# A change to a kernel

A Trainium2 kernel in raw Bass. Each change is traced through the code before it is run; then its result is given, and at the end why.

## The inputs

From the reference program:

~~~python
kernel_name = 'mk_early_fusion_d1_tok_img1024_r4_8d2848'
~~~

The reference program's inputs, by name, type and shape:

~~~text
x: float32 [16, 3, 96, 96]
txt: float32 [16, 128, 256]
L0_tok_W: float32 [768, 256]
L0_tok_b: float32 [256]
L0_tok_cls_token: float32 [1, 1, 256]
L0_attn_W_qkv: float32 [768, 256]
L0_attn_W_o: float32 [256, 256]
L0_ffn_router_w: float32 [256, 8]
L0_ffn_w1: float32 [8, 256, 1024]
L0_ffn_b1: float32 [8, 1024]
L0_ffn_w2: float32 [8, 1024, 256]
L0_ffn_b2: float32 [8, 256]
L0_ffn_gamma: float32 [8, 256]
L0_ffn_beta: float32 [8, 256]
~~~

## The kernel

This version passes the check below. Parts that the changes do not touch are left out, as marked.

~~~python
from contextlib import ExitStack
import numpy as np
import concourse.bass as bass
from concourse import mybir
F32 = mybir.dt.float32
F16 = mybir.dt.float16
BF16 = mybir.dt.bfloat16
I32 = mybir.dt.int32
U32 = mybir.dt.uint32
ALU = mybir.AluOpType
ACT = mybir.ActivationFunctionType
AX = mybir.AxisListType
P = 128
NB, CH, IMG, PATCH = 16, 3, 96, 16
# ... lines 15 to 17 left out
D = 256
KD = D // P
TXT = 128
S = 1 + NPATCH + TXT
SR = S + 1
TAIL = S - P
HEAD = 1 + NPATCH
NH, DK = 16, 16
PAIRS = NH // 2
E, FF = 8, 1024
KF = FF // P
N = NB * S
# ... lines 30 to 36 stand in the diff
LN1_EPS = 1e-5
MOE_EPS = 1e-6
MSCALE = 16.0
TAIL_UNITS = [(0, 3, 3), (6, 1, 1)]
ST_UNITS = [(0, 3), (3, 3), (6, 2)]
SLOT = 64
def wait_apart(eng, sem, value, stood):
    if not isinstance(value, int):
        value = eng.to_reg(value)
    eng.wait_ge(stood, 1)
    eng.wait_ge(sem, value)
class Chain:
    def __init__(self, eng, sem, base, stood=None):
        self.eng, self.sem, self.base, self.stood, self.n = eng, sem, base, stood, 0
    def __call__(self, ins, alone=False):
# ... lines 52 to 57 left out
def stage_attention(nc, a, wts):
    W1H, W1L, W2H, W2L = wts
    with ExitStack() as ctx:
        sb = lambda n, s, d: ctx.enter_context(nc.sbuf_tensor(n, s, d))
        ps = lambda n, s, d=F32: ctx.enter_context(nc.psum_tensor(n, s, d))
        sem = lambda n: ctx.enter_context(nc.semaphore(n))
# ... lines 64 to 73 left out
        wq_h = sb("wq_h", [P, KD, 3 * D], F16)
        wq_l = sb("wq_l", [P, KD, 3 * D], F16)
        wo_h = sb("wo_h", [P, KD, D], F16)
        wo_l = sb("wo_l", [P, KD, D], F16)
        rw = sb("rw", [P, KD, E], F32)
        mhalf = sb("mhalf", [P, 2, 1], F32)
# ... lines 80 to 85 left out
        xh = sb("xh", [P, KD, 2 * P], F16)
        xl = sb("xl", [P, KD, 2 * P], F16)
# ... lines 88 to 93 left out
        QA = sb("QA", [P, 2, PAIRS, SR], F16)
# ... lines 95 to 101 left out
        PH = sb("PH", [P, 2, PAIRS, S], F16)
        PL = PT[:, :, :, :].rearrange("p a j t -> p (a j t)").bitcast(F16)\
# ... lines 104 to 109 left out
        ohl = sb("ohl", [P, 2, KD, 2 * P], F16)
        oh, ol = ohl[:, 0], ohl[:, 1]
        x2T = ohl[:, :, :, :].rearrange("p a k t -> p (a k t)").bitcast(F32).rearrange("p (k t) -> p k t", k=KD)
# ... lines 113 to 160 left out
        def await_(eng, name, value):
            if isinstance(value, int) and value <= 0:
                return
            eng.wait_ge(s[name], value)
# ... lines 165 to 177 left out
        def _(sp):
# ... lines 179 to 185 left out
            def load_rows(dst, b, landed):
                sp.dma_start(dst[0:1, 0, :], a["cls"].rearrange("a b d -> (a b) d")).then_inc(landed, 16)
                sp.dma_start(dst[1:HEAD, 0, :], a["pe_rows"][bass.ds(b * NPATCH, NPATCH), :]).then_inc(landed, 16)
                sp.dma_start(dst[HEAD:P, 0, :], txt[bass.ds(b * TXT, P - HEAD), :]).then_inc(landed, 16)
                sp.dma_start(dst[0:TAIL, 1, :], txt[bass.ds(b * TXT + P - HEAD, TAIL), :]).then_inc(landed, 16)
            def load_w1(b):
                sp.dma_start(stg[:, :].rearrange("p (a f) -> p a f", a=1),
                             a["w1"].rearrange("e (k p) f -> p (e k) f", p=P)[:, bass.ds(b, 1), :]).then_inc(s["wst"], 16)
            def load_w2(b):
                sp.dma_start(stg[:, :].rearrange("p (a f) -> p a f", a=4),
                             a["w2"].rearrange("e (k p) f -> p (e k) f", p=P)[:, bass.ds(b * 4, 4), :]).then_inc(s["wst"], 16)
            def move_maxima(b, par):
                sp.wait_ge(s["mt_ok"], 2 * b + 2)
                rows = QA[48:113:64, par]
                sp.dma_start(rows[:, :, 0:P], mT_m[:, :]).then_inc(s["mrow"], 16)
# ... lines 201 to 204 left out
            def store_h2(b):
                sp.wait_ge(s["h2_ok"], b + 1)
                sp.dma_start(a["out"][bass.ds(b * S, P), :], HR[:, 0, :]).then_inc(s["h2_out"], 16)
                sp.dma_start(a["out"][bass.ds(b * S + P, TAIL), :], HR[0:TAIL, 1, :]).then_inc(s["h2_out"], 16)
# ... lines 209 to 215 left out
            def one(b, par):
                if there(b + 1):
                    await_(sp, "xn_ok", b + 1)
                    load_rows(H, b + 1, s["h_in"])
                if there(b) and there(b - 1):
                    await_(sp, "wlo", 2 * b)
# ... lines 222 to 224 left out
                if there(b - 2):
                    normed, stored = b - 2, 32 * (b - 2)
                    if not isinstance(b, int):
                        normed, stored = sp.to_reg(normed), sp.to_reg(stored)
                    await_(sp, "x2_ok", normed)
                    await_(sp, "h2_out", stored)
                    load_rows(HR, b - 2, s["hr_in"])
                if there(b):
                    await_(sp, "wlo", 2 * b + 1)
# ... lines 234 to 239 left out
        def _(pool):
# ... lines 241 to 255 left out
            def rsqrt(ve, rs, done, wanted, b):
                pool.wait_ge(s[wanted], b + 1)
                nc.gpsimd.tensor_tensor(rs[:, :, :], ve[:, :, :], mhalf[:, :, :], ALU.pow).then_inc(s[done], 1)
            def rope(b):
                pool.wait_ge(s["rt_ok"], 3 * b + 3)
                await_(pool, "hi_ok", 4 * b)
                nc.gpsimd.tensor_tensor(rt1[:, :, :], rt1[:, :, :], rt2[:, :, :], ALU.add).then_inc(s["rope_ok"], 1)
            def lows(b):
                pool.wait_ge(s["hi_ok"], 4 * b + 4)
                r = rt1[:, :, :].rearrange("p a (q h d) -> p a q h d", q=2, h=NH)
                for q, slot in ((0, 2), (1, 1)):
                    nc.gpsimd.tensor_tensor(blk[:, :, q, :, slot * DK:(slot + 1) * DK], r[:, :, q],
                                            blk[:, :, q, :, 0:DK], ALU.subtract).then_inc(s["lo_ok"], 1)
# ... lines 269 to 280 left out
            def weights_low(b):
                pool.wait_ge(s["ph_ok"], 3 * b + 2)
                nc.gpsimd.tensor_tensor(PL[:, 1], PT[:, 1], PH[:, 1], ALU.subtract).then_inc(s["pl_odd_ok"], 1)
                pool.wait_ge(s["ph_ok"], 3 * b + 3)
                nc.gpsimd.tensor_tensor(PLt[0:TAIL], PTt[0:TAIL], PHt[0:TAIL], ALU.subtract).then_inc(s["pl_odd_ok"], 1)
            def gates(b):
                pool.wait_ge(s["ed_ok"], b + 1)
                await_(pool, "scattered", 64 * b)
                nc.gpsimd.tensor_tensor(e1[:, :, :], ed[:, :, :], consts[:, 0:1].rearrange("p (o a) -> p o a", o=1).to_broadcast([P, 2, 1]),
                                        ALU.add).then_inc(s["gate_step"], 1)
                pool.wait_ge(s["gate_step"], 4 * b + 1)
                nc.gpsimd.tensor_tensor(XR[:, :, 0, D:D + 1], e1[:, :, :],
                                        consts[:, 1:2].rearrange("p (o a) -> p o a", o=1).to_broadcast([P, 2, 1]),
                                        ALU.pow).then_inc(s["gate_step"], 1)
                pool.wait_ge(s["gate_step"], 4 * b + 2)
                nc.gpsimd.tensor_tensor(XR[:, :, 1, D:D + 1], XR[:, :, 0, D:D + 1], ed[:, :, :], ALU.mult).then_inc(s["gate_step"], 1)
                step = consts[:, 2:3].rearrange("p (o a) -> p o a", o=1).to_broadcast([P, 2, 2])
                nc.gpsimd.tensor_tensor(dest[:, :, :], dest[:, :, :], step, ALU.add).then_inc(s["gate_step"], 1)
                pool.wait_ge(s["gate_step"], 4 * b + 4)
                nc.gpsimd.tensor_tensor(XR[:, :, :, D + 1:D + 2].rearrange("p a c o -> p a (c o)"), dest[:, :, :],
                                        consts[:, 3:4].rearrange("p (o a) -> p o a", o=1).to_broadcast([P, 2, 2]), ALU.add).then_inc(s["row_ok"], 1)
# ... lines 302 to 331 left out
        def _(act):
            act.dma_start(pw, a["tok_w"].rearrange("(k p) d -> p k d", p=P)).then_inc(s["tokw_in"], 16)
            act.dma_start(pb, a["tok_b"].rearrange("(a d) -> a d", a=1).to_broadcast([P, D])).then_inc(s["tokb_in"], 16)
# ... lines 335 to 337 left out
            nc.scalar.activation(wq_h[:, :, :], wq32, ACT.Copy, scale=WSCALE).then_inc(s["wcv"], 1)
            nc.scalar.activation(wo_h[:, :, :], wo32, ACT.Copy, scale=WSCALE).then_inc(s["wcv"], 1)
            act.wait_ge(s["cleared"], 1)
            act.wait_ge(s["wcv"], 4)
            def x_high(b):
                act.wait_ge(s["xT_ps"], b + 1)
                nc.scalar.activation(xh[:, :, :], A6[:, :].rearrange("p (k t) -> p k t", k=KD), ACT.Copy).then_inc(s["xh_ok"], 1)
            def v_copy(b, par):
                act.wait_ge(s["v_ps"], b + 1)
                await_(act, "pv_ps", b - 1)
                nc.scalar.activation(VH[:, par, :, :, 0:DK], A6[:, :].rearrange("p (a h d) -> p a h d", a=2, h=NH),
                                     ACT.Copy, scale=VSCALE / WSCALE).then_inc(s["v_ok"], 1)
            def highs(b):
                act.wait_ge(s["rope_ok"], b + 1)
                await_(act, "qa_ps", 4 * b)
                r = rt1[:, :, :].rearrange("p a (q h d) -> p a q h d", q=2, h=NH)
                for q, slot in ((0, 0), (1, 0), (0, 1), (1, 2)):
                    nc.scalar.activation(blk[:, :, q, :, slot * DK:(slot + 1) * DK], r[:, :, q], ACT.Copy).then_inc(s["hi_ok"], 1)
            def qa_evac(b, par, q):
                for u in range(2):
                    act.wait_ge(s["qa_ps"], 4 * b + 2 * q + u + 1)
                    await_(act, "st_ps", 8 * (b - 1))
                    src = AQ[:, u, :].bitcast(F16)[:, 0:4 * SR].rearrange("p (j t) -> p j t", j=4)[:, :, 0:S]
                    nc.scalar.activation((QA, KA)[q][:, par, 4 * u:4 * u + 4, 0:S], src, ACT.Copy).then_inc(s["qa_ev"], 1)
            def exps(b):
                await_(act, "pv_ps", b)
# ... lines 364 to 377 left out
            def weights_high(b):
                for odd in range(2):
                    act.wait_ge(s["sel_ok"], 7 * b + 5 + odd)
                    nc.scalar.activation(PH[:, odd], PT[:, odd], ACT.Copy).then_inc(s["ph_ok"], 1)
                act.wait_ge(s["sel_ok"], 7 * b + 7)
                nc.scalar.activation(PHt[0:TAIL], PTt[0:TAIL], ACT.Copy).then_inc(s["ph_ok"], 1)
            def w_high(b, which):
                act.wait_ge(s["wst"], 32 * b + 16 * which + 16)
                n, high = ((1, W1H), (4, W2H))[which]
                nc.scalar.activation(high[:, bass.ds(b * n, n), :], stg[:, :].rearrange("p (a f) -> p a f", a=n),
                                     ACT.Copy, scale=WSCALE).then_inc(s["whi"], 1)
            def o_high(b):
                act.wait_ge(s["ot_ps"], b + 1)
                nc.scalar.activation(oh, A7[:, :].rearrange("p (k t) -> p k t", k=KD), ACT.Copy).then_inc(s["oh_ok"], 1)
            def x2_turned(b):
                act.wait_ge(s["x2t_ps"], b + 1)
                nc.scalar.activation(x2T, A7[:, :].rearrange("p (k t) -> p k t", k=KD), ACT.Copy).then_inc(s["x2t_ok"], 1)
            def x2_copy(b):
                act.wait_ge(s["x2_ok"], b + 1)
                nc.scalar.activation(XR[:, :, 1, 0:D], XR[:, :, 0, 0:D], ACT.Copy).then_inc(s["x2b_ok"], 1)
            def logits_copy(b):
                act.wait_ge(s["lg_ps"], b + 1)
                nc.scalar.activation(lg[:, :, :], A7[:, 0:2 * E].rearrange("p (a e) -> p a e", a=2), ACT.Copy).then_inc(s["lgc_ok"], 1)
# ... lines 401 to 431 left out
        def _(dve):
            dve.wait_ge(s["wcv"], 2)
            nc.vector.scalar_tensor_tensor(out=wq_l[:, :, :], in0=wq32, scalar=WSCALE, in1=wq_h[:, :, :],
                                           op0=ALU.mult, op1=ALU.subtract).then_inc(s["wcv"], 1)
            nc.vector.scalar_tensor_tensor(out=wo_l[:, :, :], in0=wo32, scalar=WSCALE, in1=wo_h[:, :, :],
                                           op0=ALU.mult, op1=ALU.subtract).then_inc(s["wcv"], 1)
            dve.wait_ge(s["tokb_in"], 16)
            for t, (r0, n) in enumerate(tok_tiles):
                dve.wait_ge(s["emb_mm"], t + 1)
                nc.vector.tensor_tensor(emb[0:n, t, :], acc[t][0:n, :], pb[0:n, :], ALU.add).then_inc(s["emb_ok"], 1)
# ... lines 442 to 461 left out
            def norm1_apply(b):
                await_(dve, "rope_ok", b)
                dve.wait_ge(s["rs1_ok"], b + 1)
                normed(H, mv1, rs1, xn).then_inc(s["xn_ok"], 1)
            def x_low(b):
                dve.wait_ge(s["xh_ok"], b + 1)
                nc.vector.tensor_tensor(xl[:, :, :], A6[:, :].rearrange("p (k t) -> p k t", k=KD), xh[:, :, :],
                                        ALU.subtract).then_inc(s["xl_ok"], 1)
            def rotate(b):
                dve.wait_ge(s["qk_ps"], 2 * b + 2)
                await_(dve, "lo_ok", 2 * b)
# ... lines 473 to 478 left out
                nc.vector.tensor_tensor(rt1[:, :, :].rearrange("p a (h n) -> p a h n", n=DK),
                                        AQ[:, :, :].rearrange("p a (h n) -> p a h n", n=DK), cs, ALU.mult).then_inc(s["rt_ok"], 1)
                for even in range(2):
                    nc.vector.tensor_tensor(heads(rt2[:, :, :])[:, :, :, :, even], heads(AQ[:, :, :])[:, :, :, :, 1 - even],
                                            table(sinT, even), ALU.mult).then_inc(s["rt_ok"], 1)
            def maxima(b):
                u = 0
                for r in range(2):
                    for odd in range(2):
                        u += 1
                        dve.wait_ge(s["s_ps"], 8 * b + u)
                        nc.vector.tensor_reduce(mx_m[:, odd, 4 * r:4 * r + 4],
                                                AS[odd][:, :].rearrange("p (j t) -> p j t", j=4), AX.X, ALU.max).then_inc(s["s_max"], 1)
                for c0, (a0, n, gap) in zip((0, 6), TAIL_UNITS):
                    for odd in range(2):
                        u += 1
                        dve.wait_ge(s["s_ps"], 8 * b + u)
                        nc.vector.tensor_reduce(mx_t[:, c0 + odd * n:c0 + odd * n + n],
                                                AS[odd][:, 0:n * S].rearrange("p (j t) -> p j t", j=n), AX.X, ALU.max).then_inc(s["s_max"], 1)
            def weights_low(b):
                dve.wait_ge(s["ph_ok"], 3 * b + 1)
                nc.vector.tensor_tensor(PL[:, 0], PT[:, 0], PH[:, 0], ALU.subtract).then_inc(s["pl_ok"], 1)
            def v_low(b, par):
                dve.wait_ge(s["v_ok"], b + 1)
                nc.vector.scalar_tensor_tensor(out=VL[:, par, :, :, 0:DK], in0=A6[:, :].rearrange("p (a h d) -> p a h d", a=2, h=NH),
                                               scalar=VSCALE / WSCALE, in1=VH[:, par, :, :, 0:DK],
                                               op0=ALU.mult, op1=ALU.subtract).then_inc(s["vl_ok"], 1)
            def maxima_turned(b):
                dve.wait_ge(s["mt_ps"], b + 1)
                nc.vector.tensor_scalar(mT_m[:, :], AS[0][0:2 * PAIRS, 0:P], -1.0 / MSCALE, None, ALU.mult).then_inc(s["mt_ok"], 1)
                nc.vector.tensor_scalar(mT_t[:, :], AS[0][0:8, P:2 * P], -1.0 / MSCALE, None, ALU.mult).then_inc(s["mt_ok"], 1)
            def w_low(b, which):
                dve.wait_ge(s["whi"], 2 * b + which + 1)
                n, high, low = ((1, W1H, W1L), (4, W2H, W2L))[which]
                nc.vector.scalar_tensor_tensor(out=low[:, bass.ds(b * n, n), :], in0=stg[:, :].rearrange("p (a f) -> p a f", a=n),
                                               scalar=WSCALE, in1=high[:, bass.ds(b * n, n), :],
                                               op0=ALU.mult, op1=ALU.subtract).then_inc(s["wlo"], 1)
            RS = 11
            def o_norm(b):
                dve.wait_ge(s["pv_ps"], b + 1)
                await_(dve, "ot_ps", b)
# ... lines 520 to 523 left out
                for half, n in ((0, P), (1, TAIL)):
                    nc.vector.tensor_tensor(On[0:n, half, :].rearrange("p (h d) -> p h d", h=NH), sums[half][0:n, :, 0:DK],
                                            rec[0:n, half, :].rearrange("p (h a) -> p h a", a=1).to_broadcast([n, NH, DK]),
                                            ALU.mult).then_inc(s["on_ok"], 1)
            def o_low(b):
                dve.wait_ge(s["oh_ok"], b + 1)
                nc.vector.tensor_tensor(ol, A7[:, :].rearrange("p (k t) -> p k t", k=KD), oh,
                                        ALU.subtract).then_inc(s["ol_ok"], 1)
            def residual(b, link):
                dve.wait_ge(s["pj_ps"], b + 1)
                dve.wait_ge(s["hr_in"], 64 * b + 64)
                nc.vector.scalar_tensor_tensor(out=HR[:, :, :], in0=A7[:, :].rearrange("p (a t) -> p a t", a=2),
                                               scalar=1.0 / WSCALE, in1=HR[:, :, :], op0=ALU.mult, op1=ALU.add).then_inc(s["h2_ok"], 1)
                dve.wait_ge(s["h2_ok"], b + 1)
                stats(link, HR, st2, mv2, ve2).then_inc(s["ve2_ok"], 1)
            def norm2_apply(b):
                await_(dve, "scattered", 64 * b)
                dve.wait_ge(s["rs2_ok"], b + 1)
                normed(HR, mv2, rs2, XR[:, :, 0, 0:D]).then_inc(s["x2_ok"], 1)
            def choose(b, link):
# ... lines 544 to 550 left out
                nc.vector.tensor_tensor(df[:, :, :], m8[:, :, 1:2], m8[:, :, 0:1], ALU.subtract).then_inc(s["df_ok"], 1)
# ... lines 552 to 610 left out
        def _(pe):
            mm = nc.tensor.matmul
# ... lines 613 to 632 left out
            def x_turn(b):
                pe.wait_ge(s["xn_ok"], b + 1)
                await_(pe, "vl_ok", b)
                turn(A6, xn, "xT_ps")
            def project_qk(b, half):
                if half == 0:
                    pe.wait_ge(s["xl_ok"], b + 1)
                    await_(pe, "qa_ev", 4 * b)
# ... lines 641 to 665 left out
            def wait_bank(b, u):
                await_(pe, "s_max", 8 * b + (u - 2))
            def scores(b, par):
                pe.wait_ge(s["qa_ev"], 4 * b + 4)
                await_(pe, "mt_ok", 2 * b)
                u = 0
                for r in range(2):
                    for odd in range(2):
# ... lines 674 to 678 left out
                        rows = slice(64 * odd, 64 * odd + 64)
# ... lines 680 to 683 left out
                for a0, n, gap in TAIL_UNITS:
                    for odd in range(2):
# ... lines 686 to 690 left out
                        rows = slice(64 * odd, 64 * odd + 64)
# ... lines 692 to 701 left out
            def scores_turned(b, par, units):
                for u in units:
                    odd = u % 2
                    rows = slice(64 * odd, 64 * odd + 64)
                    if u >= 2:
                        wait_apart(pe, s["exp_ok"], 8 * b + u - 1, s["cleared"])
                    elif u == 0:
                        await_(pe, "on_ok", 4 * b)
# ... lines 710 to 720 left out
            def values(b, par):
                w = DK + 1
                pe.wait_ge(s["vl_ok"], b + 1)
                for odd in range(2):
                    pe.wait_ge(*((s["pl_ok"], b + 1), (s["pl_odd_ok"], 2 * b + 1))[odd])
                    for h in range(odd, NH, 2):
                        wh, wl = PH[:, odd, h // 2, 0:P], PL[:, odd, h // 2, 0:P]
# ... lines 728 to 731 left out
            def values_tail(b, par):
                w = DK + 1
                pe.wait_ge(s["pl_odd_ok"], 2 * b + 2)
                for h in range(NH):
                    odd, j = h % 2, h // 2
                    out = AT[1][0:TAIL, h * w:(h + 1) * w]
                    for n, wh, wl, half in ((P, PH[:, odd, j, P:S], PL[:, odd, j, P:S], 0),
                                            (TAIL, PHt[0:TAIL, odd, j, :], PLt[0:TAIL, odd, j, :], 1)):
                        mm(out, wh, VH[0:n, par, half, h, :], start=(half == 0), stop=False, skip_group_check=True)
                        mm(out, wh, VL[0:n, par, half, h, :], start=False, stop=False, skip_group_check=True)
                        ins = mm(out, wl, VH[0:n, par, half, h, :], start=False, stop=(half == 1), skip_group_check=True)
                ins.then_inc(s["pv_ps"], 1)
            def o_turn(b):
                pe.wait_ge(s["on_ok"], 4 * b + 4)
                await_(pe, "slot_ok", b)
                turn(A7, On, "ot_ps")
            def project(b):
                pe.wait_ge(s["ol_ok"], b + 1)
                for half in range(2):
                    for k in range(KD):
                        t = slice(half * P, half * P + P)
                        ins = three(A7[:, half * D:(half + 1) * D], oh[:, k, t], ol[:, k, t], wo_h[:, k, :], wo_l[:, k, :],
                                    k == 0, k == KD - 1)
# ... lines 755 to 758 left out
            def logits(b):
                pe.wait_ge(s["x2t_ok"], b + 1)
                for half in range(2):
                    for k in range(KD):
                        ins = mm(A7[:, half * E:(half + 1) * E], x2T[:, k, half * P:(half + 1) * P], rw[:, k, :],
                                 start=(k == 0), stop=(k == KD - 1))
                ins.then_inc(s["lg_ps"], 1)
            def ranks(b):
                pe.wait_ge(s["cnt_ok"], b + 1)
                for half in range(2):
                    out = A7[:, 32 + half * E:32 + (half + 1) * E]
                    mm(out, upper[:, :], cnt[:, half, :], start=True, stop=False)
                    ins = mm(out, ones_b[:, 0:1].to_broadcast([P, P]), runb[:, half, :], start=False, stop=True)
# ... lines 772 to 811 left out
RING = 4
FB = 2
def stage_experts(nc, a, wts):
    W1H, W1L, W2H, W2L = wts
    with ExitStack() as ctx:
        sb = lambda n, s, d: ctx.enter_context(nc.sbuf_tensor(n, s, d))
        sem = lambda n: ctx.enter_context(nc.semaphore(n))
        ident = sb("ident2", [P, P], F32)
        ones = sb("ones2", [P, P], F32)
        gam = sb("gam", [P, E, D], F32)
        bet = sb("bet", [P, E, D], F32)
# ... lines 823 to 834 stand in the diff
        zf = sb("zf", [1, E], F32)
        table = sb("table", [1, 2 * TILES], I32)
        ends = sb("ends", [1, E], I32)
        X = sb("X", [P, RING, 2, XROW], F32)
        gd = sb("gd", [P, RING, 2, 2], F32)
        xh = sb("xh2", [P, 2, KD, TR], F16)
        xl = sb("xl2", [P, 2, KD, TR], F16)
        hf = sb("hf", [P, KF, TR], F32)
        hh = sb("hh", [P, 2, KF, TR], F16)
        hl = sb("hl", [P, 2, KF, TR], F16)
        xb = sb("xb", [P, 2, 2, D], F32)
        r = sb("r", [P, 2, D], F32)
        st = sb("st", [P, 2, 6], F32)
        mv = sb("mv", [P, 2, 2], F32)
        rs = sb("rs", [P, 2, 1], F32)
        rg = sb("rg", [P, 2, 1], F32)
        ve = sb("ve", [P, 2, 1], F32)
        mhalf = sb("mhalf2", [P, 2, 1], F32)
        nrm = sb("nrm", [P, 2, D], F32)
        y = sb("y", [P, 2, 2, D], F32)
        du = sb("du", [P, 2, 2, 1], U32)
        XT = [ctx.enter_context(nc.psum_tensor(f"XT{i}", [P, KD, TR], F32)) for i in range(2)]
        HP = [ctx.enter_context(nc.psum_tensor(f"HP{i}", [P, FB, TR], F32)) for i in range(KF // FB)]
        OP = [ctx.enter_context(nc.psum_tensor(f"OP{i}", [P, 2, D], F32)) for i in range(2)]
        names = ("ve_ok rs_ok half_ok c_in params_in ends_ok tab tot_ps pad_ok pads xt_ps xh_ok xl_ok gd_ok h_ps h_ok hh_ok hl_ok o_ps xb_ok r_ok "
                 "setup_step norm_step2 nrm_ok scaled_ok y_ok y_out").split()
        s = {n: sem(n) for n in names}
        x_in = [sem(f"x_in_{i}") for i in range(RING)]
        block = ctx.enter_context(nc.Block())
# ... lines 864 to 870 stand in the diff
            for t in range(fours * RING, TILES + 3):
# ... lines 872 to 877 stand in the diff
            eng.wait_ge(sem_, value)
        def expert_of(eng, t):
            return eng.value_load(table[0:1, bass.ds(t, 1)], min_val=0, max_val=E - 1)
        def x_arrived(eng, t, c):
            eng.wait_ge(x_in[c], 16 * (t // RING + 1) if isinstance(t, int) else (t + (RING - c)) * (16 // RING))
        def two_halves(rows):
            return rows.rearrange("(h p) c -> p h c", p=P)
        pads = pad[:, :].rearrange("p (h c) -> p h c", h=2)
        def store_pads(eng, experts):
            for e in experts:
                z = eng.value_load(ends[0:1, e:e + 1], min_val=0, max_val=E * REG - TR)
                eng.dma_start(two_halves(a["slots"][bass.ds(z, TR), :]), pads).then_inc(s["pads"], 16)
        @block.sync
        def _(sp):
            for dst, n in ((tc_, "tile_c"), (ident, "ident"), (b1s, "b1_t"), (pad, "pad")):
                sp.dma_start(dst[:, :], a[n]).then_inc(s["c_in"], 16)
            sp.wait_ge(s["c_in"], 16 * 4)
            sp.dma_start(two_halves(a["slots"][E * REG:E * REG + TR, :]), pads).then_inc(s["pads"], 16)
            sp.wait_ge(s["ends_ok"], 1)
            store_pads(sp, range(E // 2))
            sp.wait_ge(s["tab"], 1)
            sp.wait_ge(s["pads"], 16 * (E + 1))
            def load(t, c):
                row = sp.value_load(table[0:1, bass.ds(t + TILES, 1)], min_val=0, max_val=E * REG)
                free = t - (RING - 1)
                if not isinstance(t, int):
                    free = sp.to_reg(free)
# ... lines 905 to 911 stand in the diff
            rounds(sp, one)
        @block.tensor
        def _(pe):
            mm = nc.tensor.matmul
            pe.wait_ge(s["pad_ok"], 1)
            mm(XT[0][:, 0, 0:E], ones[:, :], a["total"][:, :], start=True, stop=True).then_inc(s["tot_ps"], 1)
            pe.wait_ge(s["c_in"], 16 * 4)
            pe.wait_ge(s["tab"], 1)
            def turn(t, c):
# ... lines 921 to 931 stand in the diff
                    for f in range(FB):
                        for k in range(KD):
# ... lines 934 to 948 stand in the diff
                            pe.wait_ge(s["hl_ok"], (KF // FB) * t + f // FB + 1)
                        wh = W2H[:, :, :].rearrange("p a f -> p (a f)")[:, bass.ds(e * (KF * D) + f * D, D)]
                        wl = W2L[:, :, :].rearrange("p a f -> p (a f)")[:, bass.ds(e * (KF * D) + f * D, D)]
                        mm(OP[par][:, half, :], hh[:, par, f, rows], wh, start=(f == 0), stop=False)
                        mm(OP[par][:, half, :], hh[:, par, f, rows], wl, start=False, stop=False)
                        ins = mm(OP[par][:, half, :], hl[:, par, f, rows], wh, start=False, stop=(f == KF - 1))
                ins.then_inc(s["o_ps"], 1)
            turn(0, 0)
            expert = {}
            def one(t, c):
                before = (c - 1) % RING
# ... lines 960 to 963 left out
                if there(t) and there(t + 1):
                    turn(t + 1, (c + 1) % RING)
# ... lines 966 to 970 left out
        @block.scalar
        def _(act):
            act.wait_ge(s["c_in"], 16 * 4)
            act.wait_ge(s["ends_ok"], 1)
            store_pads(act, range(E // 2, E))
            for dst, n in ((b2s, "b2"), (gam, "gamma"), (bet, "beta")):
                act.dma_start(dst[:, :, :].rearrange("p e d -> p (e d)"),
                              a[n].rearrange("(o e) d -> o (e d)", o=1).to_broadcast([P, E * D])).then_inc(s["params_in"], 16)
            act.wait_ge(s["tab"], 1)
# ... lines 980 to 992 stand in the diff
                if bank == 0:
# ... lines 994 to 1000 stand in the diff
                    x_high(t + 1, (c + 1) % RING)
                if there(t):
                    e = expert_of(act, t)
                    for bank in range(KF // FB):
                        gelu(t, c, bank, e)
                        gelu_high(t, c, bank)
            rounds(act, one)
        @block.vector
        def _(dve):
            link = Chain(dve, s["setup_step"], 0)
            nc.vector.memset(ones[:, :], 1.0).then_inc(s["pad_ok"], 1)
# ... lines 1012 to 1037 stand in the diff
            link(ins)
            link(nc.vector.tensor_scalar(tf[:, 2, :], tf[:, 2, :], -float(E * REG), float(E * REG), ALU.mult, ALU.add))
            link(nc.vector.tensor_tensor(tf[:, 1, :], tf[:, 1, :], tf[:, 2, :], ALU.add))
            nc.vector.tensor_copy(table[:, :], tf[:, 0:2, :].rearrange("o a t -> o (a t)")).then_inc(s["tab"], 1)
# ... lines 1042 to 1085 stand in the diff
                ins.then_inc(s["y_ok"], 1)
            dve.wait_ge(s["params_in"], 16 * 3)
            x_low(0, 0)
            def one(t, c):
                link = Chain(dve, s["norm_step2"], (t - 2) * CH, s["tab"])
                c2 = (c - 2) % RING
                if there(t) and there(t + 1):
                    x_low(t + 1, (c + 1) % RING)
                if there(t - 2):
# ... lines 1095 to 1098 left out
                    normed(t - 2, c2, link)
                if there(t):
                    gelu_low(t, c, (2, 3))
                if there(t - 2):
                    shifted(t - 2, c2)
            rounds(dve, one)
        @block.gpsimd
        def _(pool):
            nc.gpsimd.memset(mhalf[:, :, :], -0.5).then_inc(s["half_ok"], 1)
# ... lines 1108 to 1136 stand in the diff
                if there(t - 2):
                    rsqrt(t - 2)
                if there(t - 3):
                    scatter(t - 3, (c - 3) % RING)
# ... lines 1141 to 1147 stand in the diff
        with ExitStack() as w:
            sb = lambda n, s: w.enter_context(nc.sbuf_tensor(n, s, F16))
            wts = (sb("W1H", [P, E * KD, FF]), sb("W1L", [P, E * KD, FF]),
                   sb("W2H", [P, E * KF, D]), sb("W2L", [P, E * KF, D]))
            stage_attention(nc, a, wts)
            stage_experts(nc, a, wts)
def constants():
    def bf16_bits(v):
        return (np.ascontiguousarray(v, dtype=np.float32).view(np.uint32) >> 16).astype(np.uint16)
    c = {}
    c["ident"] = np.eye(P, dtype=np.float32)
    c["ident_h"] = np.eye(P, dtype=np.float16)
    c["ident_b"] = bf16_bits(np.eye(P))
    q = np.arange(P)
    m = np.where(q[None, :] > q[:, None], np.float32(NEG), np.float32(0))
    c["mask_m"] = bf16_bits(m)
    mt = np.zeros((P, S), np.float32)
# ... lines 1165 to 1168 left out
    inv = (np.float32(10000.0) ** (np.arange(0, DK, 2, dtype=np.float32) / np.float32(DK))).astype(np.float32)
    ang = (np.arange(S, dtype=np.float32)[:, None] / inv[None, :]).astype(np.float32)
    cos, sin = np.cos(ang).astype(np.float32), np.sin(ang).astype(np.float32)
    ct = np.zeros((P, 2, DK // 2, 2), np.float32)
    st = np.zeros_like(ct)
    for half, n in ((0, P), (1, TAIL)):
# ... lines 1175 to 1178 left out
    c["cosT"] = (ct / np.float32(WSCALE)).reshape(P, 2, DK)
    c["sinT"] = (st / np.float32(WSCALE)).reshape(P, 2, DK)
    c["upper"] = bf16_bits(np.triu(np.ones((P, P), np.float32), 1))
    c["ones_b"] = bf16_bits(np.ones((P, 2)))
    r = np.zeros((P, 24), np.float32)
    r[:, 0:E] = np.arange(E)
    r[:, 8:16] = np.arange(E) * REG
    r[TAIL:, 17] = 100.0
    for half in range(2):
        for k in range(2):
            r[:, 18 + 2 * half + k] = half * P + q - S
    c["route_c"] = r
    pad = np.zeros((P, 2, XROW), np.float32)
# ... lines 1192 to 1200 stand in the diff
    import numpy as _np
    import concourse.bacc as _bacc
    from concourse import mybir as _mybir
    from concourse.bass_utils import run_bass_kernel_spmd as _run
    g = {k: _np.asarray(v) for k, v in inputs.items()}
    x = g["x"].reshape(NB, CH, GRID, PATCH, GRID, PATCH)
    arrays = {
        "patch_t": x.transpose(1, 3, 5, 0, 2, 4).reshape(CH * PATCH * PATCH, NB * NPATCH),
        "txt": g["txt"], "tok_w": g["L0_tok_W"], "tok_b": g["L0_tok_b"], "cls": g["L0_tok_cls_token"],
        "wqkv_t": g["L0_attn_W_qkv"].T, "wo_t": g["L0_attn_W_o"].T, "router": g["L0_ffn_router_w"],
        "w1": g["L0_ffn_w1"], "w2": g["L0_ffn_w2"], "b2": g["L0_ffn_b2"],
        "b1_t": g["L0_ffn_b1"].reshape(E, KF, P).transpose(2, 0, 1).reshape(P, E * KF),
# ... lines 1213 to 1218 left out
    a["out"] = nc.dram_tensor("out_0", (N + TR, D), _mybir.dt.float32, kind="ExternalOutput").ap()
    a["pe_rows"] = nc.dram_tensor("pe_rows", (NB * NPATCH, D), _mybir.dt.float32).ap()
    a["slots"] = nc.dram_tensor("slots", (E * REG + TR, XROW), _mybir.dt.float32).ap()
    build(nc, a)
    r = _run(nc, [{"in_" + n: v for n, v in arrays.items()}], core_ids=[0])
    return r.results[0]["out_0"][:N].reshape(NB, S, D)
~~~

## The check

Each version is built for the chip and then run in the instruction-level simulator with its race detector on. The run must end, and the outputs must be finite and agree with the reference within bounds. A version can fail by a data race, a semaphore race, a deadlock, NaN or inf, wrong values, a read of memory that it has not written, or a refusal by the build. The simulator fills memory that was never written with NaN and refuses most reads of bytes that still belong to an earlier tile. The race detector takes semaphore waits and drains, with what follows from them, as order. Queue order serves between TensorE's matmuls and transposes, except in the row-tile case below; on another engine it does not order a compute instruction's write after an earlier compute instruction's read, whatever the distance. It also counts as data races, when nothing orders them, two engines on one PSUM bank and 32-partition quadrant, reads included; two matmuls from different row tiles of one tiling mode into one bank and quadrant; and two Pool instructions in which different Q7 cores both read or both write the same 16 partitions, the cores being counted from each operand's start partition. A wait on an engine's compute instruction covers its earlier compute instructions. Most reads of SBUF or PSUM bytes last written under another tensor's name are refused, padding included.

## Change 1, to the kernel above

~~~diff
--- before.py
+++ after.py
@@ -30,7 +30,10 @@
 TR = 2 * P
 REG = N + TR
 XROW = D + 2
-TILES = (2 * N + E * (TR - 1)) // TR
+UNITS = (2 * N + E * (P - 1)) // P
+NS = E + 1
+NP = (UNITS - E) // 2
+TILES = NP + NS
 WSCALE = 64.0
 VSCALE = 8.0
 NEG = -1.0e30
@@ -823,12 +826,13 @@
         b2s = sb("b2s", [P, E, D], F32)
         b1s = sb("b1s", [P, E * KF], F32)
         pad = sb("pad", [P, 2 * XROW], F32)
-        tc_ = sb("tc_", [1, TILES * E + E], F32)
+        tc_ = sb("tc_", [1, TILES * E + E + TILES], F32)
         ctot = sb("ctot", [P, E], F32)
-        ni = sb("ni", [1, 2, E], I32)
-        ntf = sb("ntf", [1, E], F32)
-        cum = sb("cum", [1, 4, 2 * E], F32)
-        gap = sb("gap", [1, E], F32)
+        ni = sb("ni", [1, 3, E], I32)
+        ntf = sb("ntf", [1, 2, E], F32)
+        cum = sb("cum", [1, 2, 4, 2 * E], F32)
+        took = sb("took", [1, 3, 2 * E], F32)
+        gap = sb("gap", [1, 2, E], F32)
         ge = sb("ge", [1, TILES, E], F32)
         gp = sb("gp", [1, TILES, E], F32)
         tf = sb("tf", [1, 3, TILES], F32)
@@ -864,7 +868,7 @@
         def rounds(eng, one):
             for t in range(RING):
                 one(t, t)
-            fours = (TILES - 1) // RING
+            fours = (NP - 1) // RING
             with eng.Fori(1, fours) as g:
                 for c in range(RING):
                     one(g * RING + c, c)
@@ -872,6 +876,10 @@
                 one(t, t % RING)
         def there(t):
             return not isinstance(t, int) or 0 <= t < TILES
+        def halves(t):
+            return 2 if not isinstance(t, int) or t < NP else 1
+        def stored(t):
+            return 32 * t if not isinstance(t, int) or t <= NP else 16 * (t + NP)
         def await_(eng, sem_, value):
             if isinstance(value, int) and value <= 0:
                 return
@@ -905,7 +913,8 @@
                 await_(sp, s["xt_ps"], free)
                 await_(sp, s["gd_ok"], free)
                 await_(sp, s["xb_ok"], free)
-                sp.dma_start(X[:, c], two_halves(a["slots"][bass.ds(row, TR), :])).then_inc(x_in[c], 16)
+                nh = halves(t)
+                sp.dma_start(X[:, c, 0:nh], two_halves(a["slots"][bass.ds(row, nh * P), :])).then_inc(x_in[c], 16)
             def one(t, c):
                 if there(t):
                     load(t, c)
@@ -921,11 +930,11 @@
                 x_arrived(pe, t, c)
                 await_(pe, s["xl_ok"], t - 1)
                 for k in range(KD):
-                    for half in range(2):
+                    for half in range(halves(t)):
                         ins = nc.tensor.transpose(XT[c % 2][:, k, half * P:(half + 1) * P], X[:, c, half, k * P:(k + 1) * P], ident[:, :])
                 ins.then_inc(s["xt_ps"], 1)
             def up(t, c, e):
-                par = c % 2
+                par, n = c % 2, halves(t) * P
                 pe.wait_ge(s["xl_ok"], t + 1)
                 for bank in range(KF // FB):
                     await_(pe, s["h_ok"], (t - 1) * (KF // FB) + bank + 1)
@@ -934,15 +943,15 @@
                             off = k * FF + (bank * FB + f) * P
                             wh = W1H[:, :, :].rearrange("p a f -> p (a f)")[:, bass.ds(e * (KD * FF) + off, P)]
                             wl = W1L[:, :, :].rearrange("p a f -> p (a f)")[:, bass.ds(e * (KD * FF) + off, P)]
-                            out = HP[bank][:, f, :]
-                            mm(out, wh, xh[:, par, k, :], start=(k == 0), stop=False)
-                            mm(out, wh, xl[:, par, k, :], start=False, stop=False)
-                            ins = mm(out, wl, xh[:, par, k, :], start=False, stop=(k == KD - 1))
+                            out = HP[bank][:, f, 0:n]
+                            mm(out, wh, xh[:, par, k, 0:n], start=(k == 0), stop=False)
+                            mm(out, wh, xl[:, par, k, 0:n], start=False, stop=False)
+                            ins = mm(out, wl, xh[:, par, k, 0:n], start=False, stop=(k == KD - 1))
                     ins.then_inc(s["h_ps"], 1)
             def down(t, c, e):
                 par = c % 2
                 await_(pe, s["r_ok"], t - 1)
-                for half in range(2):
+                for half in range(halves(t)):
                     rows = slice(half * P, (half + 1) * P)
                     for f in range(KF):
                         if half == 0 and f % FB == 0:
@@ -980,13 +989,14 @@
             def x_high(t, c):
                 act.wait_ge(s["xt_ps"], t + 1)
                 await_(act, s["h_ps"], (KF // FB) * (t - 1))
-                nc.scalar.activation(xh[:, c % 2], XT[c % 2][:, :, :], ACT.Copy).then_inc(s["xh_ok"], 1)
+                n = halves(t) * P
+                nc.scalar.activation(xh[:, c % 2, :, 0:n], XT[c % 2][:, :, 0:n], ACT.Copy).then_inc(s["xh_ok"], 1)
             def gelu(t, c, bank, e):
-                n = (KF // FB) * t + bank + 1
+                n, w = (KF // FB) * t + bank + 1, halves(t) * P
                 act.wait_ge(s["h_ps"], n)
                 await_(act, s["hl_ok"], n - KF // FB)
                 for f in range(FB):
-                    ins = nc.scalar.activation(hf[:, bank * FB + f, :], HP[bank][:, f, :], ACT.Gelu,
+                    ins = nc.scalar.activation(hf[:, bank * FB + f, 0:w], HP[bank][:, f, 0:w], ACT.Gelu,
                                                bias=b1s[:, bass.ds(e * KF + (bank * FB + f), 1)], scale=1.0 / WSCALE)
                 ins.then_inc(s["h_ok"], 1)
             def gelu_high(t, c, bank):
@@ -994,7 +1004,8 @@
                     await_(act, s["o_ps"], t - 1)
                 act.wait_ge(s["h_ok"], (KF // FB) * t + bank + 1)
                 f = slice(FB * bank, FB * bank + FB)
-                nc.scalar.activation(hh[:, c % 2, f, :], hf[:, f, :], ACT.Copy).then_inc(s["hh_ok"], 1)
+                w = halves(t) * P
+                nc.scalar.activation(hh[:, c % 2, f, 0:w], hf[:, f, 0:w], ACT.Copy).then_inc(s["hh_ok"], 1)
             x_high(0, 0)
             def one(t, c):
                 if there(t) and there(t + 1):
@@ -1012,26 +1023,48 @@
             dve.wait_ge(s["c_in"], 16 * 4)
             dve.wait_ge(s["tot_ps"], 1)
             link(nc.vector.tensor_copy(ctot[:, :], XT[0][:, 0, 0:E]))
-            link(nc.vector.tensor_tensor(zf[:, :], ctot[0:1, :], tc_[:, TILES * E:], ALU.add))
+            link(nc.vector.tensor_tensor(zf[:, :], ctot[0:1, :], tc_[:, TILES * E:TILES * E + E], ALU.add))
             nc.vector.tensor_copy(ends[:, :], zf[:, :]).then_inc(s["ends_ok"], 1)
-            link(nc.vector.tensor_scalar(ntf[:, :], ctot[0:1, :], float(TR - 1), None, ALU.add))
-            link(nc.vector.tensor_copy(ni[:, 0, :], ntf[:, :]))
-            link(nc.vector.tensor_single_scalar(ni[:, 1, :], ni[:, 0, :], TR.bit_length() - 1, ALU.arith_shift_right))
-            link(nc.vector.tensor_copy(ntf[:, :], ni[:, 1, :]))
-            link(nc.vector.memset(cum[:, :, 0:E], 0.0))
-            link(nc.vector.tensor_copy(cum[:, 0, E:2 * E], ntf[:, :]))
-            for i, d in enumerate((1, 2, 4)):
-                link(nc.vector.tensor_tensor(cum[:, i + 1, E:2 * E], cum[:, i, E:2 * E], cum[:, i, E - d:2 * E - d], ALU.add))
-            link(nc.vector.tensor_scalar(gap[:, :], ntf[:, :], -float(TR), float(REG), ALU.mult, ALU.add))
+            link(nc.vector.tensor_scalar(zf[:, :], ctot[0:1, :], float(P - 1), None, ALU.add))
+            link(nc.vector.tensor_copy(ni[:, 0, :], zf[:, :]))
+            for i, shift in ((1, P.bit_length() - 1), (2, P.bit_length())):
+                ins = nc.vector.tensor_single_scalar(ni[:, i, :], ni[:, 0, :], shift, ALU.arith_shift_right)
+            link(ins)
+            link(nc.vector.tensor_copy(ntf[:, :, :], ni[:, 1:3, :]))
+            def running(group, counts):
+                link(nc.vector.tensor_copy(cum[:, group, 0, E:2 * E], counts))
+                for i, d in enumerate((1, 2, 4)):
+                    link(nc.vector.tensor_tensor(cum[:, group, i + 1, E:2 * E], cum[:, group, i, E:2 * E],
+                                                 cum[:, group, i, E - d:2 * E - d], ALU.add))
+                return cum[:, group, 3, :]
+            link(nc.vector.memset(cum[:, :, :, 0:E], 0.0))
+            pairs = running(0, ntf[:, 1, :])
+            nc.vector.memset(took[:, 1, E:2 * E], 0.0)
+            link(nc.vector.tensor_single_scalar(took[:, 0, :], pairs, float(NP), ALU.min))
+            link(nc.vector.tensor_tensor(took[:, 1, 0:E], took[:, 0, E:2 * E], took[:, 0, E - 1:2 * E - 1], ALU.subtract))
+            link(nc.vector.scalar_tensor_tensor(out=took[:, 2, 0:E], in0=took[:, 1, 0:E], scalar=-2.0, in1=ntf[:, 0, :],
+                                                op0=ALU.mult, op1=ALU.add))
+            singles = running(1, took[:, 2, 0:E])
+            nc.vector.tensor_scalar(gap[:, 0, :], took[:, 1, 0:E], -float(TR), float(REG), ALU.mult, ALU.add)
+            link(nc.vector.tensor_scalar(gap[:, 1, :], took[:, 2, 0:E], -float(P), float(REG), ALU.mult, ALU.add))
+            link(nc.vector.tensor_tensor(zf[:, :], took[:, 1, 1:E + 1], took[:, 1, 0:E], ALU.subtract))
+            link(nc.vector.scalar_tensor_tensor(out=gap[:, 1, :], in0=zf[:, :], scalar=float(TR), in1=gap[:, 1, :],
+                                                op0=ALU.mult, op1=ALU.add))
             tn = tc_[:, 0:TILES * E].rearrange("o (t e) -> o t e", e=E)
-            link(nc.vector.tensor_tensor(ge[:, :, :], tn, cum[:, 3, E:2 * E].rearrange("o (a e) -> o a e", a=1).to_broadcast([1, TILES, E]),
-                                         ALU.is_ge))
-            link(nc.vector.tensor_tensor(gp[:, :, :], ge[:, :, :],
-                                         gap[:, :].rearrange("o (a e) -> o a e", a=1).to_broadcast([1, TILES, E]), ALU.mult))
+            groups = ((slice(0, NP), NP, took[:, 0, E:2 * E], 0), (slice(NP, TILES), NS, singles[:, E:2 * E], 1))
+            for rows, n, bound, g in groups:
+                ins = nc.vector.tensor_tensor(ge[:, rows, :], tn[:, rows, :],
+                                              bound.rearrange("o (a e) -> o a e", a=1).to_broadcast([1, n, E]), ALU.is_ge)
+            link(ins)
+            for rows, n, bound, g in groups:
+                ins = nc.vector.tensor_tensor(gp[:, rows, :], ge[:, rows, :],
+                                              gap[:, g, :].rearrange("o (a e) -> o a e", a=1).to_broadcast([1, n, E]), ALU.mult)
+            link(ins)
             link(nc.vector.tensor_reduce(tf[:, 0, :], ge[:, :, :], AX.X, ALU.add))
             link(nc.vector.tensor_reduce(tf[:, 1, :], gp[:, :, :], AX.X, ALU.add))
-            link(nc.vector.scalar_tensor_tensor(out=tf[:, 1, :], in0=tn[:, :, 0], scalar=float(TR), in1=tf[:, 1, :],
-                                                op0=ALU.mult, op1=ALU.add))
+            link(nc.vector.tensor_tensor(tf[:, 1, :], tf[:, 1, :], tc_[:, TILES * E + E:], ALU.add))
+            link(nc.vector.scalar_tensor_tensor(out=tf[:, 1, NP:TILES], in0=took[:, 1, 0:1].to_broadcast([1, NS]), scalar=float(TR),
+                                                in1=tf[:, 1, NP:TILES], op0=ALU.mult, op1=ALU.add))
             link(nc.vector.tensor_scalar(tf[:, 2, :], tf[:, 0, :], float(E) - 0.5, None, ALU.is_lt))
             for j in range(2):
                 ins = nc.vector.tensor_tensor(tf[:, j, :], tf[:, j, :], tf[:, 2, :], ALU.mult)
@@ -1042,44 +1075,49 @@
             dve.wait_ge(s["tab"], 1)
             def x_low(t, c):
                 dve.wait_ge(s["xh_ok"], t + 1)
-                nc.vector.tensor_tensor(xl[:, c % 2], XT[c % 2][:, :, :], xh[:, c % 2],
+                nh = halves(t)
+                n = nh * P
+                nc.vector.tensor_tensor(xl[:, c % 2, :, 0:n], XT[c % 2][:, :, 0:n], xh[:, c % 2, :, 0:n],
                                         ALU.subtract).then_inc(s["xl_ok"], 1)
                 x_arrived(dve, t, c)
                 await_(dve, s["y_ok"], t - (RING - 1))
-                nc.vector.tensor_copy(gd[:, c], X[:, c, :, D:D + 2]).then_inc(s["gd_ok"], 1)
+                nc.vector.tensor_copy(gd[:, c, 0:nh], X[:, c, 0:nh, D:D + 2]).then_inc(s["gd_ok"], 1)
             def gelu_low(t, c, banks):
                 for bank in banks:
                     f = slice(FB * bank, FB * bank + FB)
                     dve.wait_ge(s["hh_ok"], (KF // FB) * t + bank + 1)
-                    nc.vector.tensor_tensor(hl[:, c % 2, f, :], hf[:, f, :], hh[:, c % 2, f, :], ALU.subtract).then_inc(s["hl_ok"], 1)
+                    w = halves(t) * P
+                    nc.vector.tensor_tensor(hl[:, c % 2, f, 0:w], hf[:, f, 0:w], hh[:, c % 2, f, 0:w], ALU.subtract).then_inc(s["hl_ok"], 1)
             CH = 3
             def residual(t, c, link):
                 dve.wait_ge(s["o_ps"], t + 1)
                 dve.wait_ge(s["xb_ok"], t + 1)
-                nc.vector.scalar_tensor_tensor(out=r[:, :, :], in0=OP[c % 2][:, :, :], scalar=1.0 / WSCALE, in1=xb[:, c % 2],
-                                               op0=ALU.mult, op1=ALU.add).then_inc(s["r_ok"], 1)
+                nh = halves(t)
+                nc.vector.scalar_tensor_tensor(out=r[:, 0:nh, :], in0=OP[c % 2][:, 0:nh, :], scalar=1.0 / WSCALE,
+                                               in1=xb[:, c % 2, 0:nh], op0=ALU.mult, op1=ALU.add).then_inc(s["r_ok"], 1)
                 dve.wait_ge(s["r_ok"], t + 1)
-                for half in range(2):
+                for half in range(nh):
                     ins = nc.vector.bn_stats(st[:, half, :], r[:, half, :])
                 link(ins, alone=True)
-                for half in range(2):
+                for half in range(nh):
                     ins = nc.vector.bn_aggr(mv[:, half, :], st[:, half, :])
                 link(ins)
-                nc.vector.tensor_scalar(ve[:, :, :], mv[:, :, 1:2], MOE_EPS, None, ALU.add).then_inc(s["ve_ok"], 1)
+                nc.vector.tensor_scalar(ve[:, 0:nh, :], mv[:, 0:nh, 1:2], MOE_EPS, None, ALU.add).then_inc(s["ve_ok"], 1)
             def normed(t, c, link):
                 dve.wait_ge(s["rs_ok"], t + 1)
-                link(nc.vector.tensor_tensor(rg[:, :, :], rs[:, :, :], gd[:, c, :, 0:1], ALU.mult))
+                nh = halves(t)
+                link(nc.vector.tensor_tensor(rg[:, 0:nh, :], rs[:, 0:nh, :], gd[:, c, 0:nh, 0:1], ALU.mult))
                 await_(dve, s["y_ok"], t)
-                for half in range(2):
+                for half in range(nh):
                     ins = nc.vector.tensor_scalar(nrm[:, half, :], r[:, half, :], mv[:, half, 0:1], rg[:, half, :],
                                                   ALU.subtract, ALU.mult)
                 ins.then_inc(s["nrm_ok"], 1)
-                await_(dve, s["y_out"], 32 * (t - 1))
-                nc.vector.tensor_copy(du[:, c % 2], gd[:, c, :, 1:2])
+                await_(dve, s["y_out"], stored(t - 1))
+                nc.vector.tensor_copy(du[:, c % 2, 0:nh], gd[:, c, 0:nh, 1:2])
             def shifted(t, c):
                 e = expert_of(dve, t)
                 dve.wait_ge(s["scaled_ok"], t + 1)
-                for half in range(2):
+                for half in range(halves(t)):
                     ins = nc.vector.scalar_tensor_tensor(out=y[:, c % 2, half, :],
                                                          in0=bet[:, :, :].rearrange("p e d -> p (e d)")[:, bass.ds(e * D, D)],
                                                          scalar=gd[:, c, half, 0:1], in1=nrm[:, half, :], op0=ALU.mult, op1=ALU.add)
@@ -1108,29 +1146,32 @@
             pool.wait_ge(s["half_ok"], 1)
             pool.wait_ge(s["tab"], 1)
             pool.wait_ge(s["params_in"], 16 * 3)
-            def of_expert(table_, e):
+            def of_expert(table_, e, nh):
                 row = table_[:, :, :].rearrange("p e d -> p (e d)")[:, bass.ds(e * D, D)]
-                return row.rearrange("p (h d) -> p h d", h=1).to_broadcast([P, 2, D])
+                return row.rearrange("p (h d) -> p h d", h=1).to_broadcast([P, nh, D])
             def biased(t, c):
                 e = expert_of(pool, t)
                 x_arrived(pool, t, c)
                 await_(pool, s["r_ok"], t - 1)
-                nc.gpsimd.tensor_tensor(xb[:, c % 2], X[:, c, :, 0:D], of_expert(b2s, e), ALU.add).then_inc(s["xb_ok"], 1)
+                nh = halves(t)
+                nc.gpsimd.tensor_tensor(xb[:, c % 2, 0:nh], X[:, c, 0:nh, 0:D], of_expert(b2s, e, nh), ALU.add).then_inc(s["xb_ok"], 1)
             def rsqrt(t):
                 pool.wait_ge(s["ve_ok"], t + 1)
-                nc.gpsimd.tensor_tensor(rs[:, :, :], ve[:, :, :], mhalf[:, :, :], ALU.pow).then_inc(s["rs_ok"], 1)
+                nh = halves(t)
+                nc.gpsimd.tensor_tensor(rs[:, 0:nh, :], ve[:, 0:nh, :], mhalf[:, 0:nh, :], ALU.pow).then_inc(s["rs_ok"], 1)
             def scatter(t, c):
                 if not isinstance(t, int) or t:
-                    wait_apart(pool, s["y_out"], 32 * t, s["tab"])
+                    wait_apart(pool, s["y_out"], stored(t), s["tab"])
                 wait_apart(pool, s["y_ok"], t + 1, s["tab"])
-                for half in range(2):
+                for half in range(halves(t)):
                     nc.gpsimd.indirect_dma_start(
                         out=a["out"], out_offset=bass.IndirectOffsetOnAxis(ap=du[:, c % 2, half, :], axis=0),
                         in_=y[:, c % 2, half, :], in_offset=None, compute_op=ALU.add).then_inc(s["y_out"], 16)
             def scaled(t):
                 e = expert_of(pool, t)
                 pool.wait_ge(s["nrm_ok"], t + 1)
-                nc.gpsimd.tensor_tensor(nrm[:, :, :], nrm[:, :, :], of_expert(gam, e), ALU.mult).then_inc(s["scaled_ok"], 1)
+                nh = halves(t)
+                nc.gpsimd.tensor_tensor(nrm[:, 0:nh, :], nrm[:, 0:nh, :], of_expert(gam, e, nh), ALU.mult).then_inc(s["scaled_ok"], 1)
             def one(t, c):
                 if there(t):
                     biased(t, c)
@@ -1141,7 +1182,7 @@
                 if there(t - 2):
                     scaled(t - 2)
             rounds(pool, one)
-            pool.wait_ge(s["y_out"], 32 * TILES)
+            pool.wait_ge(s["y_out"], stored(TILES))
 def build(nc, a):
     with ExitStack() as ctx:
         a["total"] = ctx.enter_context(nc.sbuf_tensor("total", [P, E], F32))
@@ -1192,9 +1233,11 @@
     for half in range(2):
         pad[:, half, D + 1] = N + half * P + q
     c["pad"] = pad.reshape(P, 2 * XROW)
-    t = np.zeros((1, TILES * E + E), np.float32)
-    t[0, :TILES * E] = np.repeat(np.arange(TILES), E)
-    t[0, TILES * E:] = np.arange(E) * REG
+    t = np.zeros((1, TILES * E + E + TILES), np.float32)
+    which = np.concatenate([np.arange(NP), np.arange(NS)])
+    t[0, :TILES * E] = np.repeat(which, E)
+    t[0, TILES * E:TILES * E + E] = np.arange(E) * REG
+    t[0, TILES * E + E:] = which * np.repeat([TR, P], [NP, NS])
     c["tile_c"] = t
     return c
 def kernel(**inputs):
~~~

### Trace

1. The diff, hunk by hunk.
   - Constants: UNITS, NS and NP are new, and TILES is redefined.
   - Buffers: tc_ gains TILES columns; ni, ntf, cum and gap grow; took is new.
   - rounds: the dynamic loop length now comes from NP. halves and stored are new helpers.
   - sp load: row count nh*P and destination X[:, c, 0:nh].
   - PE turn, up and down: widths and half counts for XT, HP and OP.
   - ACT x_high, gelu and gelu_high: widths on xh, hf and hh.
   - DVE setup: table arithmetic rewritten over zf, ni, ntf, cum, took, gap, ge, gp and tf.
   - DVE steps: widths on xl, gd, hl, r, st, mv, ve, rg, nrm, du and y.
   - Pool: widths on xb, rs and nrm, and y_out targets through stored.
   - constants: new layout of tile_c.

2. Sizes. NPATCH is 36, S = 165, N = 2640, REG = 2896. UNITS = (5280 + 1016)//128 = 49, NS = 9, NP = 41//2 = 20, TILES = 29. Are 20 pairs and 9 singles enough? Unit counts sum to at most 49. With at most 20 pairs wanted, the leftovers are one unit per expert, 8 at most. With more than 20 wanted, the singles are the total minus 40, so at most 9. The counts fit.

3. Loop split. `fours = (NP - 1) // RING` is 4, so Fori(1, 4) runs g = 1..3, t = 4..15. Look-ahead x_low(t + 1) reaches 16, below NP, so a register t is always a two-half tile. The static part runs t = 16..31. At t = 19 the look-ahead is tile 20, an integer, and halves(20) = 1. At t = 28 the look-ahead 29 is refused by there. At t = 31 only scatter(28) remains. The widths agree on every engine.

4. y_out counts. stored(20) = 640 and stored(21) = 16*41 = 656, one scatter more. stored(29) = 784 = 20*32 + 9*16. scatter(21) waits for 656, exactly tiles 0..20. normed(t) waits for stored(t - 1), so the slot c % 2 of du, last used by t - 2, is free. Both the first trip (value at most 0, skipped by await_) and the last are consistent. x_in still rises by 16 per load whatever the half count.

5. Table values. pairs is the running sum of (n + 127) >> 8, clipped at 20. took[1, 0:E] holds differences; its first subtrahend is took[0, E - 1] = min(0, 20) = 0, because cum's lower half was cleared and the slice cum[:, group, 3, :] includes it. took[2] is units minus twice that. For a pair tile, row = t*256 + sum of (2896 - 256*took), which is e*REG plus the pair offset. For single tile i, the sum over earlier experts contributes REG - 128*singles + 256*(took[e+1] - took[e]), and took[0]*256 is added, which leaves e*REG + 256*took[e] + 128*(offset). took[1, E] is read by `took[:, 1, 1:E + 1]`; it comes from `nc.vector.memset(took[:, 1, E:2 * E], 0.0)`, and the linked min that follows covers it. For unused tiles tf[2] masks the result to E*REG. The arithmetic holds.

6. Stale-half question: does a single tile read an unloaded half? It loads X[:, c, 0:1], turns half 0, and xh, xl, hf, hh, hl, OP, r and y all stop at 128 rows or one half. Nothing beyond is consumed. The half 1 bytes were also written by earlier pairs, since NP exceeds RING.

7. Padding rows. A store of 256 pad rows begins at each region's end count, so a last single or pair reading at most 127 rows past the count finds padding. tile_c at index TILES*E + E is which times 256 or 128, and its length 232 + 8 + 29 = 269 matches.

8. DVE setup ordering around zf. The lines are, in order: `link(nc.vector.tensor_tensor(zf[:, :], ctot[0:1, :], tc_[:, TILES * E:TILES * E + E], ALU.add))`, then `nc.vector.tensor_copy(ends[:, :], zf[:, :]).then_inc(s["ends_ok"], 1)`, then `link(nc.vector.tensor_scalar(zf[:, :], ctot[0:1, :], float(P - 1), None, ALU.add))`. The copy reads the 32 bytes of zf; the next instruction overwrites the same 32 bytes. Is there a wait between? The copy increments ends_ok, and no printed DVE line waits on it; only sp and act do. The body of Chain is partly left out, but Python builds the tensor_scalar argument before link is entered, so that link call cannot put its wait in front of it. The preceding link orders only the zf write. The removed line wrote ntf at this place, so zf was then never rewritten.

9. Could queue order close step 8? The Trainium skill's VectorE page says the DRAIN is a start-to-start gap and no data-visibility fence. It speaks of read-after-write there; for write-after-read the check is explicit that queue order outside TensorE does not serve. The pair is unordered on every schedule: read of zf by the copy, write of zf by the tensor_scalar. This is a data race.

10. Other reuse in setup. The third zf write (`took[:, 1, 1:E + 1]` minus) follows many linked steps, which cover the ni copy's read. The two gap writes go to separate rows and the linked second covers the first. ni rows 1 and 2 end in link(ins). The ge and gp pairs end in a link. The tf updates are linked, the two products over j by a link on the last. These are ordered.

11. Operand legality. Shifts are on int32 SBUF, as in the removed lines. `took[:, 1, 0:1].to_broadcast([1, NS])` is a source with two dims, matching tf[:, 1, NP:TILES] of 9. Pool operands stay in SBUF on partition 0. The PSUM slices stay inside their banks.

12. Space in the expert stage, per partition. Weights 131072, total 32, ident and ones 1024, gam, bet and b2s 24576, b1s 256, pad 2064: 159024. tc_ 1076, ctot 32, ni 96, ntf 64, cum 512, took 192, gap 64, ge and gp 1856, tf 348, zf 32, table 232, ends 32: 163560. X 8256, gd 64, xh and xl 4096, hf 8192, hh and hl 16384, xb 4096, r 2048, st 48, mv 16, four of 8 bytes 32, nrm 2048, y 4096, du 16: 212952. Against 208 KiB = 212992 that leaves 40 bytes. Rounding each tensor up to 32 bytes would add 200 and pass the limit, but whether raw allocation rounds is not printed, and the Trainium skill's SBUF page gives the usable size only as approximate. A refusal stays possible, not shown.

13. Weighing. The table arithmetic, trip counts and semaphore totals hold. The certain fault is the rewrite of zf directly after the ends copy without a wait, met in the expert stage's setup. A space refusal would come earlier but rests on unknown rounding. The forecast is that the race detector reports the write to zf against the copy's read.

Verdict before the run: it fails with a data race (chance of passing: 6 in 100).

### Result

The version was refused by the build.

~~~text
AssertionError: ran out of SBUF while allocating tensor y (dt.float32[128, 2, 2, 256]); need 4096B, have 3808B (base=225536, top=229344)
  line 1265, in kernel: build(nc, a)
  line 1194, in build: stage_experts(nc, a, wts)
  line 858, in stage_experts: y = sb("y", [P, 2, 2, D], F32)
  line 820, in <lambda>: sb = lambda n, s, d: ctx.enter_context(nc.sbuf_tensor(n, s, d))
~~~

## Trying a fix

Tensor `y` needs 4096 bytes per partition; 229344 - 225536 leaves 3808, so 288 are missing. Step 12 raised this possibility but left it open. `du`, allocated after `y`, needs 16 more bytes, 32 if sizes are rounded up to 32. The enlarged setup buffers, from `tc_ = sb("tc_", ...)` through the new `took`, use up the room. A repair must free 320 bytes. `gp` holds 29 * 8 * 4 = 928 and is avoidable: once `tf[:, 0, :]` has been reduced from `ge`, the product can overwrite `ge`. That keeps every width and pipeline buffer. The refusal also hid step 8's unordered rewrite of `zf`; `ntf[:, 0, :]` is free there and takes that value instead.

~~~diff
--- before.py
+++ after.py
@@ -835,5 +835,4 @@
         gap = sb("gap", [1, 2, E], F32)
         ge = sb("ge", [1, TILES, E], F32)
-        gp = sb("gp", [1, TILES, E], F32)
         tf = sb("tf", [1, 3, TILES], F32)
         zf = sb("zf", [1, E], F32)
@@ -1026,6 +1025,6 @@
             link(nc.vector.tensor_tensor(zf[:, :], ctot[0:1, :], tc_[:, TILES * E:TILES * E + E], ALU.add))
             nc.vector.tensor_copy(ends[:, :], zf[:, :]).then_inc(s["ends_ok"], 1)
-            link(nc.vector.tensor_scalar(zf[:, :], ctot[0:1, :], float(P - 1), None, ALU.add))
-            link(nc.vector.tensor_copy(ni[:, 0, :], zf[:, :]))
+            link(nc.vector.tensor_scalar(ntf[:, 0, :], ctot[0:1, :], float(P - 1), None, ALU.add))
+            link(nc.vector.tensor_copy(ni[:, 0, :], ntf[:, 0, :]))
             for i, shift in ((1, P.bit_length() - 1), (2, P.bit_length())):
                 ins = nc.vector.tensor_single_scalar(ni[:, i, :], ni[:, 0, :], shift, ALU.arith_shift_right)
@@ -1057,10 +1056,10 @@
                                               bound.rearrange("o (a e) -> o a e", a=1).to_broadcast([1, n, E]), ALU.is_ge)
             link(ins)
+            link(nc.vector.tensor_reduce(tf[:, 0, :], ge[:, :, :], AX.X, ALU.add))
             for rows, n, bound, g in groups:
-                ins = nc.vector.tensor_tensor(gp[:, rows, :], ge[:, rows, :],
+                ins = nc.vector.tensor_tensor(ge[:, rows, :], ge[:, rows, :],
                                               gap[:, g, :].rearrange("o (a e) -> o a e", a=1).to_broadcast([1, n, E]), ALU.mult)
             link(ins)
-            link(nc.vector.tensor_reduce(tf[:, 0, :], ge[:, :, :], AX.X, ALU.add))
-            link(nc.vector.tensor_reduce(tf[:, 1, :], gp[:, :, :], AX.X, ALU.add))
+            link(nc.vector.tensor_reduce(tf[:, 1, :], ge[:, :, :], AX.X, ALU.add))
             link(nc.vector.tensor_tensor(tf[:, 1, :], tf[:, 1, :], tc_[:, TILES * E + E:], ALU.add))
             link(nc.vector.scalar_tensor_tensor(out=tf[:, 1, NP:TILES], in0=took[:, 1, 0:1].to_broadcast([1, NS]), scalar=float(TR),
~~~

Dropping `gp` raises the room at `y` from 3808 to 4736 bytes, leaving 640 for `du`. The number of links stays the same, and the linked first reduction finishes reading `ge` before the product overwrites it. The later copy into `ntf` follows linked reads of its old value, and the later `zf` write is covered by earlier links. The main risk is another race or value fault in the rewritten table or single-half tiles that the refusal hid. Chance of passing: 83 in 100.

The patched version passed the check.

The pass confirms that the space suffices and that no further fault shows; the patched version was not run on a chip. "A repair must free 320 bytes" assumes rounding: unrounded, 288 + 16 = 304. The patch cures the refusal and gives up no part of the change; `ge` loses its separate product. The `zf` hunk was not tested alone; waiting on `ends_ok` before the change's `tensor_scalar` into `zf` would also order it. That a link holds back the next DVE instruction, on which the reuse of `ge`, `ntf` and `zf` rests, comes from the body of `Chain`, whose lines 52 to 57 are left out; the passing run agrees with it.

## Why change 1 failed

The deciding rule is the allocator's assertion: each tensor must fit in what remains when it is requested. TILES rising from 28 to 29, the wider setup tensors and the new `took` add 776 B of raw growth, or 800 B if each tensor is rounded up to 32 B. On that reading the kernel before the change had about 4608 B here, enough for `y` and `du`.

On a chip. The build refuses this version, so no program exists and nothing reaches a chip.

The trace in hindsight. Step 12 held the cause and let it go. Its raw sum is right: 208840 B stand before `y`. It found 40 B left and noted that rounding would add 200 B, already 160 too many, then called a refusal "possible, not shown". If a 16384 B scratch lies below, the raw sum gives 225224 B, and the message's base is 312 B higher. Rounding to 32 B explains 184 B of that; the other 128 B are not accounted for by the printed tensors. The message's `top` also lies 32 B below 224 KiB (229376 B), room that step 12 counted as free.

Step 13 then called the `zf` race "the certain fault", although a build refusal comes before any simulated instruction. With a 40 B margin, rounding four 8 B tensors (`mhalf`, `rs`, `rg`, `ve`) and the 16 B `mv` up to 32 B was enough to tip the ranking. The race of steps 8 and 9 was never run by itself. The patched version does not have it, since it writes `ntf[:, 0, :]` there. Step 11's "on partition 0" holds only for where the Pool operands start; they cover all 128 partitions.

To carry over. When a change adds or widens SBUF tensors in a stage whose byte total lies near the limit, count possible per-tensor rounding and a reserve against it. Where that count passes the limit, expect a build refusal before any race, since the simulator runs only what the build accepts.
